# A change to a kernel

A Trainium2 kernel in raw Bass. Each change is traced through the code before it is run; then its result is given, and at the end why.

## The inputs

The reference program's inputs, by name, type and shape:

~~~text
L0_attn_x: float32 [4, 512, 128]
L0_attn_emb_weight: float32 [32, 16]
L0_attn_qkv_w: float32 [3072, 128]
L0_attn_o_w: float32 [128, 1024]
L0_ffn_router_w: float32 [160, 128]
L0_ffn_expert_bias: float32 [160]
L0_ffn_w_gate: float32 [160, 64, 128]
L0_ffn_w_down: float32 [160, 128, 64]
L0_ffn_w_gate_shared: float32 [64, 128]
L0_ffn_w_down_shared: float32 [128, 64]
L0_c: float32 [4, 128]
L0_wmod: float32 [128, 768]
~~~

## The kernel

This version passes the check below. Parts that the changes do not touch are left out, as marked.

~~~python
import math
from contextlib import ExitStack
import numpy as np
import concourse.bass as bass
from concourse import mybir
from concourse.alu_op_type import AluOpType as ALU
F32 = mybir.dt.float32
F32R = mybir.dt.float32r
ACT = mybir.ActivationFunctionType
AX = mybir.AxisListType
P = 128
B, S, D = 4, 512, 128
H, HD = 16, 64
NBUCKET, MAXDIST = 32, 128
E, I, TOPK = 160, 64, 8
ROUTED = 2.5
LN_EPS, SUM_EPS = 1e-5, 1e-9
T = B * S
QT = S // P
NT = T // P
HPAIRS = H // 2
UNITS = 2 * QT
EPAIRS = E // 2
STRIP = 2 * S - P
QKV = 3 * H * HD
HIGH, LOW = 0, 1
PASSES = ((HIGH, HIGH), (HIGH, LOW), (LOW, HIGH))
BANK_PROJ, BANK_S, BANK_T, BANK_O, BANK_Y = 0, 2, 4, 6, 7
BANK_ACC, BANK_G = 0, 4
DEPTH = 4
HALF = T // 2
ROUND = 2 * DEPTH
LAG = 3
def adaln_block(nc, x, emb, qkv_t, o_t, router_t, expert_bias, gate_t_in, down_t, gate_shared_t,
                down_shared_t, c_t, wmod, bucket_onehot, identity, out):
    G = HPAIRS * UNITS
    PAIR_STACKED = 8 * 16
    STACKED = PAIR_STACKED * HPAIRS // 2
    bias_rows = nc.dram_tensor("bias_rows", [H, 2 * S], F32, kind="Internal").ap()
    comb_rows = nc.dram_tensor("comb_rows", [EPAIRS, 2, T], F32, kind="Internal").ap()
    ctx = ExitStack()
    with ctx:
        def sb(name, shape, dt=F32):
            return ctx.enter_context(nc.sbuf_tensor(name, shape, dt))
        def sem(name):
            return ctx.enter_context(nc.semaphore(name))
        ps = ctx.enter_context(nc.psum_tensor("ps", [P, 8, 512], F32))
        ident = sb("ident", [P, P])
        x_all = sb("x_all", [P, B, QT * D])
        wT = sb("wT", [P, 2, QKV], F32R)
        woT = sb("woT", [P, HPAIRS, D])
        hT = sb("hT", [P, B, 2, S], F32R)
        hcur = sb("hcur", [P, 2, S], F32R)
        strips = sb("strips", [P, H * STRIP])
        PT = sb("PT", [P, 2, 2 * QT * S])
        work = PT[:, :, :].rearrange("p a n -> p (a n)")
        qk = sb("qk", [P, 4, S], F32R)
        qkL = qk[:, 0:2, :]
        qkH = qk[:, 2:4, :]
        stack = sb("stack", [P, 2, 2, 2, S], F32R)
        k_low = sb("k_low", [P, 2, S], F32R)
        kLow = (k_low[:, :, :], hT[:, 0, :, :])
        v_sb = sb("v_sb", [P, 2, QT, 4 * HD])
        prob = sb("prob", [P, UNITS, S])
        oT = sb("oT", [P, 2, S])
        yT = sb("yT", [P, S])
        nmax = sb("nmax", [P, UNITS])
        rsum = sb("rsum", [P, UNITS])
        rinv = sb("rinv", [P, UNITS])
        modT = sb("modT", [P, 6, B])
        gate_t = sb("gate_t", [P, 2, B])
        cT = sb("cT", [P, B])
        cS = sb("cS", [P, B])
        stats = sb("stats", [P, NT, 6])
        mv = sb("mv", [P, NT, 2])
        std = sb("std", [P, NT])
        rstd = sb("rstd", [P, NT])
        routerT = sb("routerT", [P, E])
        wgsT = sb("wgsT", [P, I])
        wdsT = sb("wdsT", [I, D])
        ebias = sb("ebias", [P, 2])
        values = v_sb[:, :, :, :].rearrange("p a t n -> p (a t n)")
        onehot = work[0:NBUCKET, 0:2 * S]
        row_sb = work[0:H, 2 * S:4 * S]
        xn = work[:, 2048:4096].rearrange("p (n d) -> p n d", d=D)
        qkv_in = work[:, 4096:4096 + QKV]
        h_full = (prob[:, 0, :], work[:, 4096 + QKV:4096 + QKV + S], work[:, 4096 + QKV + S:8192],
                  prob[:, UNITS - 1, :])
        wmod_sb = strips[:, 0:6 * D]
        emb_sb = strips[0:NBUCKET, 6 * D:6 * D + H]
        strip3 = strips[:, :].rearrange("p (h n) -> p h n", h=H)
        h2 = work[:, 0:2048].rearrange("p (c s) -> p c s", c=B)
        xn2 = work[:, 2048:4096].rearrange("p (n d) -> p n d", d=D)
        top8 = work[:, 6656:6784].rearrange("p (n k) -> p n k", k=TOPK)
        tsum = sb("tsum", [P, 2, NT])
        comb = strips[:, 0:NT * E].rearrange("p (n e) -> p n e", e=E)
        probsT = strips[:, NT * E:NT * E + T]
        probsT2 = strips[0:E - P, NT * E + T:NT * E + 2 * T]
        cb = strips[:, 0:DEPTH * T].rearrange("p (r t) -> p r t", r=DEPTH)
        combT = strips[:, 8192:8192 + T]
        combT2 = strips[0:E - P, 10240:10240 + T]
        w_in = strips[:, 12288:12288 + DEPTH * 2 * P].rearrange("p (r n) -> p r n", r=DEPTH)
        wT_flat = wT[:, :, :].rearrange("p a n -> p (a n)")
        w_parts = wT_flat[:, 0:DEPTH * 4 * P].rearrange("p (r m n) -> p r m n", r=DEPTH, m=2)
        silu = values.rearrange("p (a n) -> p a n", a=2)
        weighted = work[:, 0:4 * HALF].rearrange("p (a n) -> p a n", n=HALF)
        h_high = stack[:, :, :, :, :].rearrange("p a b c s -> p (a b c s)").rearrange("p (a n) -> p a n", n=HALF)
        h_low = wT_flat[:, 2 * HALF:6 * HALF].rearrange("p (a n) -> p a n", n=HALF)
        hw = prob[:, 0:B, :]
        ld = {n: sem("ld_" + n) for n in ("ident", "c", "wmod", "emb", "onehot", "x0", "x", "qkv0", "qkv1", "ow",
                                          "small", "row", "strips0", "strips1", "strips2", "strips3", "strips4", "hcur")}
        sil_done, mod_mm = sem("sil_done"), sem("mod_mm")
        row_mm, row_out = sem("row_mm"), sem("row_out")
        grp_mm, grp_high, grp_used = sem("grp_mm"), sem("grp_high"), sem("grp_used")
        var_done, std_done, xn_done, full_done = sem("var_done"), sem("std_done"), sem("xn_done"), sem("full_done")
        dve_step, s_stats = sem("dve_step"), sem("new_stats")
        w_high, w_split = sem("w_high"), sem("w_split")
        s_qk, s_qkh, s_qkl = sem("qk_projected"), sem("qk_high"), sem("qk_low")
        s_stack = [sem("stack_even"), sem("stack_odd")]
        s_s, s_ttr, s_exp, s_t = sem("scores"), sem("biased"), sem("exped"), sem("transposed")
        s_ca, s_cd = sem("copied_by_act"), sem("copied_by_dve")
        s_v, s_vc, s_pv = sem("v_projected"), sem("v_copied"), sem("pv_done")
        s_rinv, s_prob, s_o = sem("sums_inverted"), sem("normalised"), sem("o_copied")
        s_ymm, s_yg, s_ytr, s_x2 = sem("y_added"), sem("y_gated"), sem("y_transposed"), sem("x_updated")
        s_comb_late, s_first_rows = sem("combine_late"), sem("first_rows_loaded")
        s_back, s_kept = sem("probs_transposed"), sem("top_kept")
        s_lg, s_sig, s_comb, s_ctr, s_cev, s_cst = (sem("logits"), sem("sigmoid"), sem("combine"),
                                                    sem("comb_transposed"), sem("comb_copied"), sem("comb_stored"))
        s_sg, s_ss, s_sd = sem("shared_gate"), sem("shared_silu"), sem("shared_down")
        s_wi = [sem(f"weights_loaded{r}") for r in range(DEPTH)]
        s_cb = [sem(f"rows_loaded{r}") for r in range(DEPTH)]
        s_wh, s_w = sem("weights_high"), sem("weights_split")
        s_g, s_silu, s_mul, s_d = sem("gated"), sem("silu_done"), sem("weighted"), sem("down_done")
        s_hh, s_hl = sem("weighted_high"), sem("weighted_low")
        s_z, s_ztr, s_fin, s_out = sem("z_done"), sem("z_transposed"), sem("final"), sem("stored")
        QKV_STEPS = (0, 2, 4, 1, 3, 5)
        FIRST_ORDER = (0, 3, 1, 2)
        FIRST_BANKS = (BANK_S, BANK_O, BANK_Y, BANK_T + 1)
        STRIP_PARTS = (0, 2, 4, 8, 12)
        X2_AHEAD = 1
        def copied(b, g):
            return (s_ca if g % 2 == 0 else s_cd), b * (G // 2) + (g // 2 + 1)
        def copy_unit(copy, n, u):
            head, qt = divmod(u, QT)
            dst = PT[:, n % 2, head * QT * S:(head + 1) * QT * S].rearrange("p (k s) -> p k s", s=S)
            return copy(dst[:, :, qt * P:(qt + 1) * P],
                        ps[:, BANK_T + u % 2, :].rearrange("p (k s) -> p k s", s=P))
        LOGITS = (BANK_PROJ, BANK_S, BANK_PROJ, BANK_S)
        PROBS = (BANK_O, BANK_T, BANK_O, BANK_T)
        COMBS = (BANK_S, BANK_S, BANK_O, BANK_T)
        apart = sem("apart")
        block = ctx.enter_context(nc.Block())
        @block.sync
        def _(sp):
            def load_x(batches, name):
                sp.dma_start(x_all[:, batches, :].rearrange("p b (t d) -> p b t d", d=D),
                             x[batches].rearrange("b (t p) d -> p b t d", p=P)).then_inc(ld[name], 16)
            def load_qkv(part):
                sp.dma_start(qkv_in.rearrange("p (n c) -> p n c", n=3)[:, :, part * 512:(part + 1) * 512],
                             qkv_t.rearrange("p (n c) -> p n c", n=3)[:, :, part * 512:(part + 1) * 512]
                             ).then_inc(ld[f"qkv{part}"], 16)
            load_x(slice(0, 1), "x0")
            sp.dma_start(emb_sb, emb).then_inc(ld["emb"], 16)
            sp.dma_start(onehot, bucket_onehot).then_inc(ld["onehot"], 16)
            sp.dma_start(cT[:, :], c_t).then_inc(ld["c"], 16)
            sp.dma_start(wmod_sb, wmod).then_inc(ld["wmod"], 16)
            sp.dma_start(ident[:, :], identity).then_inc(ld["ident"], 16)
            load_qkv(0)
            load_x(slice(1, B), "x")
            sp.wait_ge(row_out, 2)
            sp.dma_start(bias_rows, row_sb).then_inc(ld["row"], 16)
            sp.wait_ge(ld["row"], 16)
            sp.wait_ge(mod_mm, 1)
            def load_strips(k):
                first, end = (STRIP_PARTS + (H,))[k:k + 2]
                src = bass.AP(bias_rows.tensor, first * 2 * S, [[1, P], [2 * S, end - first], [1, STRIP]])
                sp.dma_start(strip3[:, first:end, :], src).then_inc(ld[f"strips{k}"], 16)
            load_strips(0)
            load_qkv(1)
            def stack_pair(b, n):
                par = n % 2
                if n >= 2:
                    sp.wait_ge(s_s, b * G + UNITS * (n - 1))
                    sp.sem_inc(apart, 1)
                projected = b * HPAIRS + (n + 1)
                halves = ((0, slice(0, HD), slice(HD, P)), (1, slice(HD, P), slice(0, HD)))
                sp.wait_ge(s_qkh, projected)
                sp.sem_inc(apart, 1)
                for head, own, _ in halves:
                    sp.dma_start(stack[own, par, head, :, :].bitcast(F32),
                                 qkH[own, :, :].bitcast(F32)).then_inc(s_stack[par], 16)
                sp.wait_ge(s_qkl, projected)
                sp.sem_inc(apart, 1)
                for head, own, other in halves:
                    sp.dma_start(stack[other, par, head, :, :].bitcast(F32),
                                 qk[own, 0:4:3, :].bitcast(F32)).then_inc(s_stack[par], 16)
                    sp.dma_start(kLow[par][own, head, :].bitcast(F32),
                                 qkL[own, 1, :].bitcast(F32)).then_inc(s_stack[par], 16)
                    sp.dma_start(kLow[par][other, head, :].bitcast(F32),
                                 qkL[own, 1, :].bitcast(F32)).then_inc(s_stack[par], 16)
            stack_pair(0, 0)
            load_strips(1)
            sp.dma_start(woT[:, :, :], o_t.rearrange("(n p) d -> p n d", p=P)).then_inc(ld["ow"], 16)
            stack_pair(0, 1)
            load_strips(2)
            load_strips(3)
            stack_pair(0, 2)
            load_strips(4)
            stack_pair(0, 3)
            sp.dma_start(routerT[:, :], router_t).then_inc(ld["small"], 16)
            sp.dma_start(wgsT[:, :], gate_shared_t).then_inc(ld["small"], 16)
            sp.dma_start(wdsT[:, :], down_shared_t).then_inc(ld["small"], 16)
            sp.dma_start(ebias[:, 0:1], expert_bias[0:P, :]).then_inc(ld["small"], 16)
            sp.dma_start(ebias[0:E - P, 1:2], expert_bias[P:E, :]).then_inc(ld["small"], 16)
            for b in range(B - 1):
                for n in range(2, HPAIRS + 2):
                    if n == HPAIRS - 2:
                        sp.wait_ge(s_v, b * HPAIRS + HPAIRS)
                        sp.sem_inc(apart, 1)
                        sp.dma_start(hcur[:, :, :].bitcast(F32), hT[:, bass.ds(b + 1, 1), :, :].rearrange(
                            "p o l s -> p (o l) s").bitcast(F32)).then_inc(ld["hcur"], 16)
                    stack_pair(b, n + 2)
            for n in range(2, HPAIRS - 2):
                stack_pair(B - 1, n + 2)
            def load_weights(i, r):
                at = i * (DEPTH * P) + r * P
                sp.dma_start(w_in[:, r, 0:P], gate_t_in[:, bass.ds(at, P)]).then_inc(s_wi[r], 16)
                sp.dma_start(w_in[:, r, P:2 * P], down_t[bass.ds(at, P), :]).then_inc(s_wi[r], 16)
            def load_rows(i, r, tokens=slice(0, T), loaded=None):
                for half in range(2):
                    row = comb_rows[bass.ds(i * DEPTH + r, 1), half, tokens]
                    sp.dma_start(cb[half * I:(half + 1) * I, r, tokens], row.broadcast_to(
                        [I, tokens.stop - tokens.start])).then_inc(loaded or s_cb[r], 16)
            sp.wait_ge(s_ttr, B * G)
            for r in range(DEPTH):
                load_weights(0, r)
            flat = comb_rows.rearrange("n two t -> (n two) t")
            for b in range(B):
                sp.wait_ge(s_cev, 2 * (b + 1))
                sp.dma_start(flat[0:P, b * S:(b + 1) * S], combT[:, b * S:(b + 1) * S]).then_inc(s_cst, 16)
                sp.dma_start(flat[P:E, b * S:(b + 1) * S], combT2[:, b * S:(b + 1) * S]).then_inc(s_cst, 16)
                if b == 1:
                    sp.wait_ge(s_cst, 64)
                    load_rows(0, 0, slice(0, HALF), s_first_rows)
            sp.wait_ge(s_cst, 32 * B)
            load_rows(0, 0, slice(HALF, T))
            for r in range(1, DEPTH):
                load_rows(0, r)
            with sp.Fori(0, EPAIRS // DEPTH - 1) as i:
                for r in range(DEPTH):
                    sp.wait_ge(s_w, i * DEPTH + (r + 1))
                    sp.sem_inc(apart, 1)
                    load_weights(i + 1, r)
                    sp.wait_ge(s_mul, i * ROUND + 2 * (r + 1))
                    sp.sem_inc(apart, 1)
                    load_rows(i + 1, r)
            for b in range(B):
# ... lines 258 to 262 left out
        def _(pe):
# ... lines 264 to 275 left out
            def transpose_first(b):
                pe.wait_ge(xn_done, b + 1)
                for t in range(QT):
                    last = nc.tensor.transpose(ps[:, FIRST_BANKS[b], t * P:(t + 1) * P], xn[:, QT * b + t, :],
                                               ident[:, :])
                last.then_inc(grp_mm, 1)
# ... lines 282 to 295 left out
            def project_v(b, i):
                half, hp = i % 2, 2 * (i // 2) % HPAIRS
                pe.wait_ge(s_qkl, b * HPAIRS + max(i + 1, 2))
                for t in (2 * half, 2 * half + 1):
                    for k, (a, m) in enumerate(PASSES):
                        last = nc.tensor.matmul(
                            ps[:, BANK_PROJ + half, (t % 2) * 256:(t % 2 + 1) * 256],
                            hcur[:, a, t * P:(t + 1) * P],
                            wT[:, m, 2 * H * HD + hp * P:2 * H * HD + (hp + 2) * P],
                            start=k == 0, stop=k == 2)
                last.then_inc(s_v, 1)
            def scores(b, n, u):
                head, qt = divmod(u, QT)
                par, g = n % 2, n * UNITS + u
                if u == 0:
                    pe.wait_ge(s_stack[par], b * STACKED + PAIR_STACKED * (n // 2 + 1))
                if g >= 2:
                    pe.wait_ge(s_ttr, b * G + (g - 1))
                nc.tensor.matmul(ps[:, BANK_S + g % 2, :], stack[:, par, head, 0, qt * P:(qt + 1) * P],
                                 stack[:, par, head, 1, :], start=True, stop=False)
                nc.tensor.matmul(ps[:, BANK_S + g % 2, :], stack[:, par, head, 0, qt * P:(qt + 1) * P],
                                 kLow[par][:, head, :], start=False, stop=True).then_inc(s_s, 1)
            def transpose_probs(b, n, u):
                g = UNITS * n + u
                pe.wait_ge(s_prob, b * G + (g + 1))
                if g >= 2:
                    pe.wait_ge(*copied(b, g - 2))
                for kb in range(QT):
                    last = nc.tensor.transpose(ps[:, BANK_T + u % 2, kb * P:(kb + 1) * P],
                                               prob[:, u, kb * P:(kb + 1) * P], ident[:, :])
                last.then_inc(s_t, 1)
            def attend(b, n, kb):
                if kb == 0:
                    for unit in (UNITS - 2, UNITS - 1):
                        pe.wait_ge(*copied(b, UNITS * n + unit))
                    pe.wait_ge(s_vc, b * HPAIRS + (2 * (n // 2) + 2))
                    if n >= 1:
# ... lines 333 to 341 left out
            def project_out(b, n):
                hp = n % HPAIRS
                pe.wait_ge(s_o, b * HPAIRS + (n + 1))
                if hp == 0:
                    pe.wait_ge(s_x2, b + (n // HPAIRS + X2_AHEAD))
                nc.tensor.matmul(ps[:, BANK_Y, :], woT[:, hp, :], oT[:, n % 2, :], start=hp == 0,
                                 stop=hp == HPAIRS - 1, skip_group_check=True).then_inc(s_ymm, 1)
            def transpose_y(b):
                pe.wait_ge(s_yg, b + 1)
                for t in range(QT):
                    last = nc.tensor.transpose(ps[:, BANK_Y, t * P:(t + 1) * P], yT[:, t * P:(t + 1) * P], ident[:, :])
                last.then_inc(s_ytr, 1)
# ... lines 354 to 417 left out
            def transpose_normed(b):
                pe.wait_ge(xn_done, B + b + 1)
                for t in range(QT):
                    last = nc.tensor.transpose(ps[:, BANK_S + b, t * P:(t + 1) * P], xn2[:, QT * b + t, :], ident[:, :])
                last.then_inc(grp_mm, 1)
            def logits(b):
                pe.wait_ge(full_done, B + max(b, 1) + 1)
                if b >= 2:
                    pe.wait_ge(s_sig, 2 * (b - 1))
                nc.tensor.matmul(ps[:, LOGITS[b], :], routerT[:, 0:P], h2[:, b, :], start=True,
                                 stop=True).then_inc(s_lg, 1)
                nc.tensor.matmul(ps[0:E - P, LOGITS[b] + 1, :], routerT[:, P:E], h2[:, b, :], start=True,
                                 stop=True).then_inc(s_lg, 1)
            def transpose_sigmoids(b):
                pe.wait_ge(s_sig, 2 * (b + 1))
                if b >= 2:
                    pe.wait_ge(s_kept, b - 1)
                if b == 1:
                    pe.wait_ge(full_done, 2 * B)
                for t in range(QT):
                    at = ps[:, PROBS[b] + t // 2, (t % 2) * E:(t % 2 + 1) * E]
                    n = b * S + t * P
                    nc.tensor.transpose(at[:, 0:P], probsT[:, n:n + P], ident[:, :])
                    last = nc.tensor.transpose(at[:, P:E], probsT2[:, n:n + P], ident[0:E - P, 0:E - P])
                last.then_inc(s_back, 1)
# ... lines 443 to 471 left out
            def shared_gate(b):
                pe.wait_ge(s_sig, 2 * (2 + (b >= 2) + 1))
                nc.tensor.matmul(ps[0:I, BANK_ACC + b, :], wgsT[:, :], h2[:, b, :], start=True,
                                 stop=True).then_inc(s_sg, 1)
# ... lines 476 to 480 left out
            def shared_down(b):
                pe.wait_ge(s_ss, b + 1)
                return nc.tensor.matmul(ps[:, BANK_ACC + b, :], wdsT[:, :], hw[0:I, b, :], start=True, stop=False,
                                        skip_group_check=True)
# ... lines 485 to 493 left out
            def product(bank, weights, rows, start, stop):
                for k, (a, m) in enumerate(PASSES):
                    for c in range(2):
                        last = nc.tensor.matmul(ps[:, bank + c, :], weights(a), rows(m, c), start=start and k == 0,
                                                stop=stop and k == 2, skip_group_check=True)
                return last
            def gate(i, k):
                r, half = divmod(k, 2)
                return product(BANK_G + 2 * half, lambda a: w_parts[:, r, a, 0:P],
                               lambda m, c: hT[:, 2 * half + c, m, :], True, True)
            def down(k, stop):
                k = k % ROUND
                r, half = divmod(k, 2)
                ring = (h_high, h_low)
                return product(BANK_ACC + 2 * half, lambda a: w_parts[:, r, a, P:2 * P],
                               lambda m, c: ring[m][:, k % 4, c * S:(c + 1) * S], False, stop)
            def round_of(i, first):
                for k in range(ROUND):
                    r, half = divmod(k, 2)
                    if half == 0:
                        pe.wait_ge(s_w, i * DEPTH + (r + 1))
                    if not (first and k < 2):
                        pe.wait_ge(s_silu, i * ROUND + (k - 1))
                    gate(i, k).then_inc(s_g, 1)
                    if not (first and k < LAG):
                        pe.wait_ge(s_hl, i * ROUND + (k + 1 - LAG))
                        down(k - LAG, False).then_inc(s_d, 1)
# ... lines 521 to 538 left out
        def _(act):
            act.wait_ge(ld["c"], 16)
            nc.scalar.activation(cS[:, :], cT[:, :], ACT.Silu).then_inc(sil_done, 1)
            def deviation(tiles, count):
                act.wait_ge(var_done, count)
                nc.scalar.activation(std[:, tiles], mv[:, tiles, 1], ACT.Sqrt).then_inc(std_done, 1)
            def qkv_high(part):
                act.wait_ge(ld[f"qkv{part}"], 16)
                for k in QKV_STEPS[3 * part:3 * part + 3]:
                    nc.scalar.mul(wT[:, HIGH, k * 512:(k + 1) * 512], qkv_in[:, k * 512:(k + 1) * 512],
                                  HD ** -0.5 if k < 2 else 1.0).then_inc(w_high, 1)
            def first_high(n):
                b = FIRST_ORDER[n]
                act.wait_ge(full_done, n + 1)
                nc.scalar.copy(hcur[:, HIGH, :] if b == 0 else hT[:, b, HIGH, :], h_full[b]).then_inc(grp_high, 1)
# ... lines 554 to 559 left out
            def qk_high(b, n):
                act.wait_ge(s_qk, b * HPAIRS + (n + 1))
                if n >= 1:
                    act.wait_ge(s_stack[(n - 1) % 2], b * STACKED + PAIR_STACKED * ((n - 1) // 2 + 1))
                nc.scalar.copy(qkH[:, :, :], ps[:, BANK_PROJ:BANK_PROJ + 2, :]).then_inc(s_qkh, 1)
            def exponential(b, n, u):
                act.wait_ge(s_ttr, b * G + (UNITS * n + u + 1))
                nc.scalar.activation(prob[:, u, :], prob[:, u, :], ACT.Exp, bias=nmax[:, u:u + 1],
                                     scale=-1.0, accum_out=rsum[:, u:u + 1]).then_inc(s_exp, 1)
            def copy_probs(b, n, u):
                act.wait_ge(s_t, b * G + (UNITS * n + u + 1))
                if u == 0 and n >= 2:
                    act.wait_ge(s_pv, b * HPAIRS + (n - 1))
                copy_unit(nc.scalar.copy, n, u).then_inc(s_ca, 1)
            def copy_v(b, i):
                act.wait_ge(s_v, b * HPAIRS + (i + 1))
                half = i % 2
                nc.scalar.copy(v_sb[:, (i // 2) % 2, 2 * half:2 * half + 2, :].rearrange("p t n -> p (t n)"),
                               ps[:, BANK_PROJ + half, :]).then_inc(s_vc, 1)
            def pair(b, n, final=False):
                exponential(b, n, 0)
                exponential(b, n, 1)
                if n == 0:
                    qk_high(b, 1)
                if n >= 1:
                    copy_probs(b, n - 1, 4)
                exponential(b, n, 2)
                exponential(b, n, 3)
                if n == 0:
                    copy_v(b, 0)
                if not (final and n >= HPAIRS - 1):
                    copy_v(b, n + 1)
                if n >= 1:
                    copy_probs(b, n - 1, 6)
                exponential(b, n, 4)
                exponential(b, n, 5)
                if n == 0:
                    first_high(2)
                    first_high(3)
                copy_probs(b, n, 0)
                exponential(b, n, 6)
                exponential(b, n, 7)
                if not (final and n >= HPAIRS - 2):
                    qk_high(b, n + 2)
                copy_probs(b, n, 2)
            qk_high(0, 0)
            deviation(slice(QT, NT), 2)
            qkv_high(1)
            nc.scalar.activation(cS[:, 0:1], cT[:, 0:1], ACT.Exp)
            first_high(1)
            pair(0, 0)
            pair(0, 1)
            for b in range(B - 1):
                for n in range(2, HPAIRS + 2):
                    pair(b, n)
            for n in range(2, HPAIRS):
                pair(B - 1, n, True)
            copy_probs(B - 1, HPAIRS - 1, 4)
            copy_probs(B - 1, HPAIRS - 1, 6)
            deviation(slice(0, NT), 3)
            nc.scalar.activation(cS[:, 0:1], cT[:, 0:1], ACT.Sigmoid)
            def modulate(b):
                act.wait_ge(grp_mm, B + b + 1)
                nc.scalar.activation(h2[:, b, :], ps[:, BANK_S + b, :], ACT.Identity, bias=modT[:, 3, b:b + 1],
                                     scale=modT[:, 4, b:b + 1]).then_inc(full_done, 1)
            def sigmoids(b):
                for part, (rows, to) in enumerate(((slice(0, P), probsT), (slice(0, E - P), probsT2))):
                    act.wait_ge(s_lg, 2 * b + part + 1)
                    nc.scalar.activation(to[:, b * S:(b + 1) * S], ps[rows, LOGITS[b] + part, :], ACT.Sigmoid,
                                         bias=ebias[rows, part:part + 1]).then_inc(s_sig, 1)
            modulate(0)
            modulate(1)
            sigmoids(0)
            modulate(2)
            modulate(3)
            for b in range(1, B):
                sigmoids(b)
                nc.scalar.copy(hT[:, b - 1, HIGH, :], h2[:, b - 1, :]).then_inc(grp_high, 1)
            nc.scalar.copy(hT[:, B - 1, HIGH, :], h2[:, B - 1, :]).then_inc(grp_high, 1)
            def scale_comb(b):
                act.wait_ge(s_kept, b + 1)
                for t in range(QT * b, QT * (b + 1)):
                    last = nc.scalar.activation(comb[:, t, :], comb[:, t, :], ACT.Copy, scale=tsum[:, 1, t:t + 1])
                last.then_inc(s_comb, 1)
            def copy_comb(b):
                act.wait_ge(s_ctr, b + 1)
                bank = COMBS[b]
                nc.scalar.copy(combT[:, b * S:(b + 1) * S], ps[:, bank, :]).then_inc(s_cev, 1)
                nc.scalar.copy(combT2[:, b * S:(b + 1) * S], ps[0:E - P, bank + 1, :]).then_inc(s_cev, 1)
            for b in range(B):
                act.wait_ge(s_sg, b + 1)
                nc.scalar.activation(hw[0:I, b, :], ps[0:I, BANK_ACC + b, :], ACT.Silu).then_inc(s_ss, 1)
            scale_comb(0)
            scale_comb(1)
            for b in range(B):
                copy_comb(b)
            def weights_high(i, r):
                act.wait_ge(s_wi[r], i * 32 + 32)
                nc.scalar.copy(w_parts[:, r, HIGH, :], w_in[:, r, :]).then_inc(s_wh, 1)
            def product_high(i, k):
                act.wait_ge(s_mul, i * ROUND + (k + 1))
                nc.scalar.copy(h_high[:, k % 4, :], weighted[:, k % 4, :]).then_inc(s_hh, 1)
            def round_of(i, first, final):
                for k in range(ROUND):
                    r, half = divmod(k, 2)
                    act.wait_ge(s_g, i * ROUND + (k + 1))
                    if not (first and k < 2):
                        act.wait_ge(s_mul, i * ROUND + (k - 1))
                    nc.scalar.activation(silu[:, k % 2, :], ps[:, BANK_G + 2 * half:BANK_G + 2 * half + 2, :].rearrange(
                        "p c s -> p (c s)"), ACT.Silu).then_inc(s_silu, 1)
                    if not (first and k == 0):
                        product_high(i, k - 1)
                    if half == 1 and not (final and r >= DEPTH - 2):
                        weights_high(i + (r + 2) // DEPTH, (r + 2) % DEPTH)
            rounds = EPAIRS // DEPTH
            weights_high(0, 0)
            weights_high(0, 1)
            round_of(0, True, False)
            with act.Fori(1, rounds - 1) as i:
                round_of(i, False, False)
            round_of(rounds - 1, False, True)
            product_high(rounds, -1)
            for b in range(B):
                act.wait_ge(s_d, rounds * ROUND - (b < 2))
                nc.scalar.activation(hw[:, b, :], ps[:, BANK_ACC + b, :], ACT.Copy,
                                     scale=modT[:, 5, b:b + 1]).then_inc(s_z, 1)
        @block.gpsimd
        def _(pool):
            def normalise(b, n, u):
                if u % 2 == 0:
                    pool.wait_ge(s_rinv, b * (G // 2) + (UNITS * n + u) // 2 + 1)
                nc.gpsimd.tensor_scalar(prob[:, u, :], prob[:, u, :], rinv[:, u:u + 1], None,
                                        ALU.mult).then_inc(s_prob, 1)
            for b in range(B):
                for n in range(HPAIRS):
                    for u in range(UNITS):
                        normalise(b, n, u)
        @block.vector
        def _(dve):
            steps = [0]
            def then(ins):
                steps[0] += 1
                ins.then_inc(dve_step, 1)
                dve.wait_ge(dve_step, steps[0])
            def statistics(b):
                for t in range(QT):
                    last = nc.vector.bn_stats(stats[:, QT * b + t, :], x_all[:, b, t * D:(t + 1) * D])
                then(last)
                for t in range(QT):
                    last = nc.vector.bn_aggr(mv[:, QT * b + t, :], stats[:, QT * b + t, :])
                return last
            def add_eps(tiles):
                nc.vector.tensor_scalar_add(mv[:, tiles, 1], mv[:, tiles, 1], LN_EPS).then_inc(var_done, 1)
            def invert_deviation(tiles, count):
                dve.wait_ge(std_done, count)
                then(nc.vector.reciprocal(rstd[:, tiles], std[:, tiles]))
            def norm(b, dst):
                for n in range(QT * b, QT * (b + 1)):
                    last = nc.vector.tensor_scalar(dst[:, n, :], x_all[:, b, (n % QT) * D:(n % QT + 1) * D],
                                                   mv[:, n, 0:1], rstd[:, n:n + 1], ALU.subtract, ALU.mult)
                last.then_inc(xn_done, 1)
            def qkv_low(n):
                k = QKV_STEPS[n]
                dve.wait_ge(w_high, n + 1)
                nc.vector.scalar_tensor_tensor(
                    out=wT[:, LOW, k * 512:(k + 1) * 512], in0=qkv_in[:, k * 512:(k + 1) * 512],
                    scalar=HD ** -0.5 if k < 2 else 1.0, in1=wT[:, HIGH, k * 512:(k + 1) * 512].bitcast(F32),
                    op0=ALU.mult, op1=ALU.subtract).then_inc(w_split, 1)
            def modulate(n):
                b = FIRST_ORDER[n]
                dve.wait_ge(grp_mm, b + 1)
                nc.vector.tensor_scalar(h_full[b], ps[:, FIRST_BANKS[b], :], modT[:, 1, b:b + 1], modT[:, 0, b:b + 1],
                                        ALU.mult, ALU.add).then_inc(full_done, 1)
            def modulated_low(n, dst, src):
                dve.wait_ge(grp_high, n + 1)
                nc.vector.tensor_tensor(dst[:, LOW, :], src, dst[:, HIGH, :].bitcast(F32),
                                        ALU.subtract).then_inc(grp_used, 1)
            def first_low(n):
                b = FIRST_ORDER[n]
                modulated_low(n, hcur if b == 0 else hT[:, b, :, :], h_full[b])
            def sign_gates():
                for j in (2, 5):
                    then(nc.vector.tensor_scalar(gate_t[:, 0, :], modT[:, j, :], 0.0, 2.0, ALU.is_ge, ALU.mult))
                    then(nc.vector.scalar_tensor_tensor(out=gate_t[:, 1, :], in0=modT[:, j, :], scalar=-1.0,
                                                        in1=modT[:, j, :], op0=ALU.mult, op1=ALU.max))
                    then(nc.vector.tensor_scalar(gate_t[:, 1, :], gate_t[:, 1, :], 0.25, None, ALU.max))
                    then(nc.vector.scalar_tensor_tensor(out=modT[:, j, :], in0=gate_t[:, 0, :], scalar=-1.0,
                                                        in1=gate_t[:, 1, :], op0=ALU.add, op1=ALU.mult))
            dve.wait_ge(ld["x0"], 16)
            then(statistics(0))
            add_eps(slice(0, QT))
            invert_deviation(slice(0, QT), 1)
            norm(0, xn)
            dve.wait_ge(mod_mm, 1)
            then(nc.vector.tensor_copy(modT[:, :, :].rearrange("p j b -> p (j b)"), ps[:, BANK_O, 0:6 * B]))
            for j in (1, 4):
                then(nc.vector.tensor_scalar_add(modT[:, j, :], modT[:, j, :], 1.0))
            modulate(0)
            for n in range(3):
                qkv_low(n)
            first_low(0)
            dve.wait_ge(ld["x"], 16)
            for b in range(1, 3):
                then(statistics(b))
            nc.vector.memset(gate_t[:, 1, 1:2], 0.0).then_inc(s_x2, X2_AHEAD)
            def qk_low(b, n):
                dve.wait_ge(s_qkh, b * HPAIRS + (n + 1))
                nc.vector.tensor_tensor(qkL[:, :, :], ps[:, BANK_PROJ:BANK_PROJ + 2, :],
                                        qkH[:, :, :].bitcast(F32), ALU.subtract).then_inc(s_qkl, 1)
            def add_bias(b, n, u):
                head, qt = divmod(u, QT)
                g = UNITS * n + u
                dve.wait_ge(s_s, b * G + (g + 1))
                if g == UNITS - 1:
                    dve.wait_ge(grp_used, 2)
                if n >= 1:
                    dve.wait_ge(s_t, b * G + (g - UNITS + 1))
                dve.sem_inc(apart, 1)
                if u == 0 and 2 * n in STRIP_PARTS:
                    dve.wait_ge(ld[f"strips{STRIP_PARTS.index(2 * n)}"], 16)
                at = strip3[:, 2 * (n % HPAIRS) + head, qt * P:qt * P + S]
                backwards = bass.AP(at.tensor, at.offset + S - 1, [list(at.ap[0]), [-1, S]])
                nc.vector.tensor_tensor_reduce(out=prob[:, u, :], in0=ps[:, BANK_S + u % 2, :],
                                               in1=backwards, scale=-1.0, scalar=3.0e38,
                                               op0=ALU.add, op1=ALU.min,
                                               accum_out=nmax[:, u:u + 1]).then_inc(s_ttr, 1)
            def copy_probs(b, n, u):
                dve.wait_ge(s_t, b * G + (UNITS * n + u + 1))
                if u == 1 and n >= 2:
                    dve.wait_ge(s_pv, b * HPAIRS + (n - 1))
                copy_unit(nc.vector.tensor_copy, n, u).then_inc(s_cd, 1)
            def invert_sums(b, n, u):
                g = UNITS * n + u
                dve.wait_ge(s_exp, b * G + (g + 2))
                if n >= 1:
                    dve.wait_ge(s_prob, b * G + (g - UNITS + 2))
                nc.vector.reciprocal(rinv[:, u:u + 2], rsum[:, u:u + 2]).then_inc(s_rinv, 1)
            def copy_o(b, n):
                dve.wait_ge(s_pv, b * HPAIRS + (n + 1))
                if n >= 2:
                    dve.wait_ge(s_ymm, b * HPAIRS + (n - 1))
                nc.vector.tensor_copy(oT[:, n % 2, :], ps[:, BANK_O, :]).then_inc(s_o, 1)
            def gate_y(b):
                dve.wait_ge(s_ymm, b * HPAIRS + HPAIRS)
                nc.vector.tensor_scalar(yT[:, :], ps[:, BANK_Y, :], modT[:, 2, bass.ds(b, 1)], None,
                                        ALU.mult).then_inc(s_yg, 1)
            def new_statistics(b):
                dve.wait_ge(s_x2, b + (1 + X2_AHEAD))
                for t in range(QT):
                    last = nc.vector.bn_stats(
                        stats[:, bass.ds(b * QT + t, 1), :].rearrange("p o k -> p (o k)"),
                        x_all[:, bass.ds(b, 1), t * D:(t + 1) * D].rearrange("p o d -> p (o d)"))
                last.then_inc(s_stats, 1)
            def update_x(b):
                dve.wait_ge(s_ytr, b + 1)
                x_b = x_all[:, bass.ds(b, 1), :].rearrange("p o n -> p (o n)")
                nc.vector.tensor_tensor(x_b, x_b, ps[:, BANK_Y, :], ALU.add).then_inc(s_x2, 1)
            def pair(b, n, final=False):
                add_bias(b, n, 0)
                add_bias(b, n, 1)
                if n == 0:
                    first_low(1)
                    qk_low(b, 1)
                if n == 2 and b >= 1:
                    update_x(b - 1)
                    new_statistics(b - 1)
                invert_sums(b, n, 0)
                if n >= 2:
                    copy_o(b, n - 2)
                if n >= 1:
                    copy_probs(b, n - 1, 5)
                add_bias(b, n, 2)
                add_bias(b, n, 3)
                if n == 0:
                    modulate(2)
                    modulate(3)
                invert_sums(b, n, 2)
                if n >= 1:
                    copy_probs(b, n - 1, 7)
                add_bias(b, n, 4)
                add_bias(b, n, 5)
                if n == HPAIRS + 1:
                    gate_y(b)
                if n == 0:
                    qkv_low(3)
                    qkv_low(4)
                    qkv_low(5)
                invert_sums(b, n, 4)
                copy_probs(b, n, 1)
                add_bias(b, n, 6)
                add_bias(b, n, 7)
                if n == 0:
                    first_low(2)
                    first_low(3)
                invert_sums(b, n, 6)
                copy_probs(b, n, 3)
                if not (final and n >= HPAIRS - 2):
                    qk_low(b, n + 2)
            qk_low(0, 0)
            then(statistics(3))
            add_eps(slice(QT, NT))
            invert_deviation(slice(QT, NT), 2)
            for b in range(1, B):
                norm(b, xn)
            modulate(1)
            pair(0, 0)
            pair(0, 1)
            sign_gates()
            for b in range(B - 1):
                for n in range(2, HPAIRS + 2):
                    pair(b, n)
            for n in range(2, HPAIRS):
                pair(B - 1, n, True)
            copy_o(B - 1, HPAIRS - 2)
            copy_probs(B - 1, HPAIRS - 1, 5)
            copy_probs(B - 1, HPAIRS - 1, 7)
            copy_o(B - 1, HPAIRS - 1)
            gate_y(B - 1)
            update_x(B - 1)
            new_statistics(B - 1)
            dve.wait_ge(s_stats, B)
            for n in range(NT):
                last = nc.vector.bn_aggr(mv[:, n, :], stats[:, n, :])
            then(last)
            add_eps(slice(0, NT))
            invert_deviation(slice(0, NT), 3)
            for b in range(B):
                norm(b, xn2)
            def keep_top(b):
                first = QT * b
                tiles = slice(first, first + QT)
                banks = PROBS[b]
                probs = [ps[:, banks + t // 2, (t % 2) * E:(t % 2 + 1) * E] for t in range(QT)]
                dve.wait_ge(s_back, b + 1)
                for t in range(QT):
                    last = nc.vector.max(top8[:, first + t, :], probs[t])
                then(last)
                sums, scales = tsum[:, 0, tiles], tsum[:, 1, tiles]
                def replace(t):
                    return nc.vector.match_replace(comb[:, first + t, :], top8[:, first + t, :], probs[t], 0.0)
                nc.vector.tensor_reduce(sums, top8[:, tiles, :], AX.X, ALU.add).then_inc(dve_step, 1)
                replace(0)
                dve.wait_ge(dve_step, steps[0] + 1)
                nc.vector.tensor_scalar_add(sums, sums, SUM_EPS).then_inc(dve_step, 1)
                replace(1)
                dve.wait_ge(dve_step, steps[0] + 2)
                nc.vector.reciprocal(scales, sums).then_inc(dve_step, 1)
                replace(2)
                dve.wait_ge(dve_step, steps[0] + 3)
                nc.vector.tensor_scalar(scales, scales, ROUTED, None, ALU.mult).then_inc(dve_step, 1)
                steps[0] += 4
                then(replace(3))
                nc.vector.tensor_tensor(comb[:, tiles, :].rearrange("p (k n) e -> p k (n e)", k=2),
                                        ps[:, banks:banks + 2, 0:2 * E],
                                        comb[:, tiles, :].rearrange("p (k n) e -> p k (n e)", k=2),
                                        ALU.subtract).then_inc(s_kept, 1)
            for b in range(B):
                keep_top(b)
            for b in range(2, B):
                dve.wait_ge(s_kept, b + 1)
                for t in range(QT * b, QT * (b + 1)):
                    last = nc.vector.tensor_scalar(comb[:, t, :], comb[:, t, :], tsum[:, 1, t:t + 1], None, ALU.mult)
                last.then_inc(s_comb_late, 1)
            for b in range(B):
                modulated_low(B + b, hT[:, b, :, :], h2[:, b, :])
            def weights_low(i, r):
                dve.wait_ge(s_wh, i * DEPTH + (r + 1))
                nc.vector.tensor_tensor(w_parts[:, r, LOW, :], w_in[:, r, :], w_parts[:, r, HIGH, :].bitcast(F32),
                                        ALU.subtract).then_inc(s_w, 1)
            def product_low(i, k):
                dve.wait_ge(s_hh, i * ROUND + (k + 1))
                nc.vector.tensor_tensor(h_low[:, k % 4, :], weighted[:, k % 4, :], h_high[:, k % 4, :].bitcast(F32),
                                        ALU.subtract).then_inc(s_hl, 1)
            def round_of(i, first, final):
                for k in range(ROUND):
                    r, half = divmod(k, 2)
                    if first and k == 0:
                        dve.wait_ge(s_first_rows, 32)
                    elif half == 0 or (first and k == 1):
                        dve.wait_ge(s_cb[r], i * 32 + 32)
                    dve.wait_ge(s_silu, i * ROUND + (k + 1))
                    if not (first and k < 4):
                        dve.wait_ge(s_hl, i * ROUND + (k - 3))
                    nc.vector.tensor_tensor(weighted[:, k % 4, :], silu[:, k % 2, :],
                                            cb[:, r, half * HALF:(half + 1) * HALF], ALU.mult).then_inc(s_mul, 1)
                    if not (first and k == 0):
                        product_low(i, k - 1)
                    if half == 1 and not (final and r >= DEPTH - 2):
                        weights_low(i + (r + 2) // DEPTH, (r + 2) % DEPTH)
            rounds = EPAIRS // DEPTH
            weights_low(0, 0)
            weights_low(0, 1)
            dve.wait_ge(s_sd, 1)
            round_of(0, True, False)
            with dve.Fori(1, rounds - 1) as i:
                round_of(i, False, False)
            round_of(rounds - 1, False, True)
            product_low(rounds, -1)
            for b in range(B):
                dve.wait_ge(s_ztr, b + 1)
                nc.vector.tensor_tensor(x_all[:, b, :], x_all[:, b, :], ps[:, BANK_G + b % 2, :],
                                        ALU.add).then_inc(s_fin, 1)
def bucket_table():
    half = NBUCKET // 2
    exact = half // 2
    table = np.zeros((NBUCKET, 2 * S), np.float32)
    for col in range(2 * S - 1):
        rel = (S - 1) - col
        n = abs(rel)
        bucket = n
        if n >= exact:
            ratio, bucket = MAXDIST // exact, exact
            while bucket < half - 1 and n ** (half - exact) >= exact ** (half - exact) * ratio ** (bucket + 1 - exact):
                bucket += 1
        table[bucket + (half if rel > 0 else 0), col] = 1.0
    return table
_LAYOUT = {
    "L0_attn_x": None,
    "L0_attn_emb_weight": None,
# ... lines 979 to 989 left out
def kernel(**inputs):
# ... lines 991 to 997 left out
    for name, a in given:
        arrays[f"in_{name}"] = a
        args.append(nc.dram_tensor(f"in_{name}", a.shape, mybir.dt.from_np(a.dtype), kind="ExternalInput").ap())
    out = nc.dram_tensor("out_block", (B, S, D), F32, kind="ExternalOutput").ap()
# ... lines 1002 to 1005 left out
~~~

## The check

Each version is built for the chip and then run in the instruction-level simulator with its race detector on. The run must end, and the outputs must be finite and agree with the reference within bounds. A version can fail by a data race, a semaphore race, a deadlock, NaN or inf, wrong values, a read of memory that it has not written, or a refusal by the build. The simulator fills memory that was never written with NaN and refuses most reads of bytes that still belong to an earlier tile.

## Change 1, to the kernel above

~~~diff
--- before.py
+++ after.py
@@ -67,6 +67,7 @@
         nmax = sb("nmax", [P, UNITS])
         rsum = sb("rsum", [P, UNITS])
         rinv = sb("rinv", [P, UNITS])
+        minus_one = sb("minus_one", [P, 2])
         modT = sb("modT", [P, 6, B])
         gate_t = sb("gate_t", [P, 2, B])
         cT = sb("cT", [P, B])
@@ -120,6 +121,7 @@
         s_s, s_ttr, s_exp, s_t = sem("scores"), sem("biased"), sem("exped"), sem("transposed")
         s_ca, s_cd = sem("copied_by_act"), sem("copied_by_dve")
         s_v, s_vc, s_pv = sem("v_projected"), sem("v_copied"), sem("pv_done")
+        s_exponents = sem("exponents_set")
         s_rinv, s_prob, s_o = sem("sums_inverted"), sem("normalised"), sem("o_copied")
         s_ymm, s_yg, s_ytr, s_x2 = sem("y_added"), sem("y_gated"), sem("y_transposed"), sem("x_updated")
         s_comb_late, s_first_rows = sem("combine_late"), sem("first_rows_loaded")
@@ -686,10 +688,15 @@
         @block.gpsimd
         def _(pool):
             def normalise(b, n, u):
+                g = UNITS * n + u
                 if u % 2 == 0:
-                    pool.wait_ge(s_rinv, b * (G // 2) + (UNITS * n + u) // 2 + 1)
+                    pool.wait_ge(s_exp, b * G + (g + 2))
+                    nc.gpsimd.tensor_tensor(rinv[:, u:u + 2], rsum[:, u:u + 2], minus_one[:, :], ALU.pow).then_inc(s_rinv, 1)
+                    pool.wait_ge(s_rinv, b * (G // 2) + g // 2 + 1)
                 nc.gpsimd.tensor_scalar(prob[:, u, :], prob[:, u, :], rinv[:, u:u + 1], None,
                                         ALU.mult).then_inc(s_prob, 1)
+            nc.gpsimd.memset(minus_one[:, :], -1.0).then_inc(s_exponents, 1)
+            pool.wait_ge(s_exponents, 1)
             for b in range(B):
                 for n in range(HPAIRS):
                     for u in range(UNITS):
@@ -788,12 +795,6 @@
                 if u == 1 and n >= 2:
                     dve.wait_ge(s_pv, b * HPAIRS + (n - 1))
                 copy_unit(nc.vector.tensor_copy, n, u).then_inc(s_cd, 1)
-            def invert_sums(b, n, u):
-                g = UNITS * n + u
-                dve.wait_ge(s_exp, b * G + (g + 2))
-                if n >= 1:
-                    dve.wait_ge(s_prob, b * G + (g - UNITS + 2))
-                nc.vector.reciprocal(rinv[:, u:u + 2], rsum[:, u:u + 2]).then_inc(s_rinv, 1)
             def copy_o(b, n):
                 dve.wait_ge(s_pv, b * HPAIRS + (n + 1))
                 if n >= 2:
@@ -823,7 +824,6 @@
                 if n == 2 and b >= 1:
                     update_x(b - 1)
                     new_statistics(b - 1)
-                invert_sums(b, n, 0)
                 if n >= 2:
                     copy_o(b, n - 2)
                 if n >= 1:
@@ -833,7 +833,6 @@
                 if n == 0:
                     modulate(2)
                     modulate(3)
-                invert_sums(b, n, 2)
                 if n >= 1:
                     copy_probs(b, n - 1, 7)
                 add_bias(b, n, 4)
@@ -844,14 +843,12 @@
                     qkv_low(3)
                     qkv_low(4)
                     qkv_low(5)
-                invert_sums(b, n, 4)
                 copy_probs(b, n, 1)
                 add_bias(b, n, 6)
                 add_bias(b, n, 7)
                 if n == 0:
                     first_low(2)
                     first_low(3)
-                invert_sums(b, n, 6)
                 copy_probs(b, n, 3)
                 if not (final and n >= HPAIRS - 2):
                     qk_low(b, n + 2)
~~~

### Trace

1. The diff, in order.
- Hunk 1 adds `minus_one`, SBUF, [128, 2] fp32, 8 bytes per partition.
- Hunk 2 adds the semaphore `s_exponents`.
- Hunk 3 changes `normalise` on GpSimd. At even `u` it waits `s_exp`, computes `rinv[:, u:u+2]` from `rsum[:, u:u+2]` and `minus_one` with `ALU.pow`, increments `s_rinv`, then waits `s_rinv`. A memset of `minus_one` with its wait precedes the loops.
- Hunk 4 removes `invert_sums` on VectorE with its waits on `s_exp` and `s_prob`.
- Hunks 5 to 8 remove its four calls in `pair`.

2. Space. Large buffers in bytes per partition: ident 512, x_all 8192, wT 24576, woT 4096, hT 16384, hcur 4096, strips 57344, PT 32768, qk 8192, stack 16384, k_low 4096, v_sb 8192, prob 16384, oT 4096, yT 2048. These give 207360. The small ones (nmax, rsum, rinv 96; modT 96; gate_t 32; cT and cS 32; stats 384; mv 128; std and rstd 128; routerT 640; wgsT 256; wdsT 512; ebias 8; tsum 128) add 2440, for 209800. The Trainium skill's SBUF page gives about 208 KiB usable, 212992 bytes. Eight more bytes, even padded to 32, leave about 3,000 bytes.

3. Is the new operand set legal on GpSimd? All three operands of `nc.gpsimd.tensor_tensor(rinv..., rsum..., minus_one..., ALU.pow)` are SBUF, fp32, [128, 2], element-aligned; no PSUM is touched. Whether `pow` is admitted for two tensors on this engine the Trainium skill does not say. No printed line contradicts it, so a small risk stays open. Numerically, a positive sum to the power -1 is its reciprocal, and the sum contains the exponential of the row's own maximum, so it is not zero.

4. Who writes `minus_one`? `nc.gpsimd.memset(minus_one[:, :], -1.0).then_inc(s_exponents, 1)` followed by `pool.wait_ge(s_exponents, 1)`, before the first pow. Both columns and all partitions are covered.

5. Counts, with G = 64 and G // 2 = 32. First trip b=0, n=0, u=0: g=0, wait `s_exp` 2, pow raises `s_rinv` to 1, wait 1. Then u=2: `s_exp` 4, `s_rinv` 2. Middle trip b=1, n=3, u=4: g=28, `s_exp` 94, `s_rinv` 32+14+1 = 47; pows before it are 32+14 = 46, so its own makes 47. Last trip b=3, n=7, u=6: g=62, `s_exp` 256, `s_rinv` 96+31+1 = 128. ACT issues 256 exponentials in all and 128 pows exist. Only GpSimd now increments and waits on `s_rinv`, so no other increment can satisfy the wait.

6. Does the pow read finished sums, and does normalise read finished exponentials? `exponential` attaches `.then_inc(s_exp, 1)` to the activation that writes both `prob[:, u, :]` and `rsum[:, u:u + 1]`. Count g+2 covers units u and u+1. The wait on `s_rinv` then sits between the pow and the `tensor_scalar` using `rinv`, so the same-engine read after write is closed too.

7. Can the pow overwrite `rinv` while the previous pair's normalise still reads it? The removed `dve.wait_ge(s_prob, b * G + (g - UNITS + 2))` guarded that. Take b=0, n=1, u=0, g=8: the pow waits `s_exp` 10; exponential (1,1) waits `s_ttr` 10; its add_bias has g=9 and waits `s_t` 9-8+1 = 2; the transpose of unit 1 waits `s_prob` 2. That is normalise (0,1), the last reader of `rinv[:, 0:2]`. The order survives by that chain. In later batches VectorE's n runs to 9 with b one lower: b=0, n=8, u=1 has g=65 and waits `s_t` 58, which is unit (7,1), so the chain holds across batches.

8. Can ACT overwrite `rsum` or VectorE overwrite `nmax` and `prob` too early? add_bias of the next n waits `s_t` for the same u, hence `s_prob` for it. That normalise comes after the `s_rinv` wait, hence after the pow that read both sums, which in turn followed both exponentials. Closed for even and odd u.

9. The old chain to `s_prob` ran through VectorE at `invert_sums`; it now runs through `s_ttr`, earlier in VectorE's order. Which VectorE accesses between the two could become unordered? In `pair(0, 0)` these are `first_low(1)`, `qk_low(0, 1)`, `modulate(2)`, `modulate(3)`, `qkv_low(3..5)` and `first_low(2)`, `first_low(3)`.
- `qkv_low` reads work columns 4096 to 7168. They are overwritten first by `copy_probs(0, 1, 0)` on ACT, which waits `s_t` 9, then `s_prob` 9, `s_exp` 10, `s_ttr` 10. That is add_bias (1,1), issued after all of `pair(0, 0)`; the PSUM page calls the VectorE queue strict FIFO.
- `first_low(2)` and `first_low(3)` read columns 7168 to 8192, overwritten by units 4 to 7 of n=1, whose chain passes `s_ttr` 14 or later.
- `first_low(1)` reads `prob[:, 7, :]`; add_bias 7 waits `grp_used` 2.

10. PSUM banks for the same accesses. `modulate(1)` reads bank 5 before `pair(0, 0)`, and the first transpose into bank 5 needs `s_prob` 2, so `s_ttr` 2. `modulate(2)` and `modulate(3)` read banks 6 and 7. The first `attend` waits for copied unit 7, which VectorE makes in `pair(0, 1)`; bank 7 waits `s_o` from VectorE later still. The inner waits of `attend` and `project_qk` are partly left out and are not relied on.

11. VectorE instructions that now stand side by side. `update_x` to `new_statistics` has its `s_x2` wait; `copy_o` waits `s_pv` and `s_ymm`; each `copy_probs` waits `s_t`. `gate_y` reads `modT` after the waits inside `sign_gates`. None took its operand's readiness from the removed `s_exp` wait.

12. Can it deadlock? GpSimd waits `s_exp` g+2, the same event VectorE waited on. ACT needs only `s_ttr` for those, and add_bias only `s_s` and the previous n's `s_t`. VectorE loses a wait, so no cycle is formed: for n=0 the pow needs add_bias 0 and 1, which come before `copy_probs(b, n, 1)`.

13. Weighing. Counts, reuse and the rerouted order all close. The riskiest new access is the pow's overwrite of `rinv`, closed by `dve.wait_ge(s_t, b * G + (g - UNITS + 1))` behind `s_exp`. What remains is the build's acceptance of a two-tensor `pow` on GpSimd. The forecast is a pass.

Verdict before the run: it passes the check (chance of passing: 85 in 100).

### Result

The version passed the check. It also gave the right result on a Trainium2 chip.

## Why change 1 passed

A near version failed with a semaphore race:

~~~text
SemaphoreRace: SP (I-67) increments semaphore 187:apart from 1 to 2 and is not ordered after Pool (I-5654)'s wait for it >= 1, which can be met by Pool (I-5652) (incremented it to 1) and also by this update: on hardware the wait may pass after either.
~~~

From that version to this one:

~~~diff
--- before.py
+++ after.py
@@ -122,4 +122,5 @@
         s_ca, s_cd = sem("copied_by_act"), sem("copied_by_dve")
         s_v, s_vc, s_pv = sem("v_projected"), sem("v_copied"), sem("pv_done")
+        s_exponents = sem("exponents_set")
         s_rinv, s_prob, s_o = sem("sums_inverted"), sem("normalised"), sem("o_copied")
         s_ymm, s_yg, s_ytr, s_x2 = sem("y_added"), sem("y_gated"), sem("y_transposed"), sem("x_updated")
@@ -695,6 +696,6 @@
                 nc.gpsimd.tensor_scalar(prob[:, u, :], prob[:, u, :], rinv[:, u:u + 1], None,
                                         ALU.mult).then_inc(s_prob, 1)
-            nc.gpsimd.memset(minus_one[:, :], -1.0).then_inc(apart, 1)
-            pool.wait_ge(apart, 1)
+            nc.gpsimd.memset(minus_one[:, :], -1.0).then_inc(s_exponents, 1)
+            pool.wait_ge(s_exponents, 1)
             for b in range(B):
                 for n in range(HPAIRS):
~~~

The place most open to failure is the ordering of the memset before the first pow. In this version `nc.gpsimd.memset(minus_one[:, :], -1.0).then_inc(s_exponents, 1)` is the only printed increment of `s_exponents`. `pool.wait_ge(s_exponents, 1)` can therefore pass only once the constants are written.

The near version used `apart` in both lines. SP and VectorE also raise that semaphore, with `sp.sem_inc(apart, 1)` in `stack_pair` and `dve.sem_inc(apart, 1)` in `add_bias`. The message says that Pool I-5654's wait for >= 1 can be met by Pool I-5652 or by SP I-67. I-5652 is likely the memset, and I-67 likely the first `sem_inc` of `stack_pair`. On hardware SP's increment could thus release the wait with `minus_one` not yet written; that outcome is not run.

The deciding rule behind the message: an increment that a `>=` wait does not count, but that can also help meet it, must be ordered after the wait or after the increments that the wait counts.

Reuse of `rinv` also holds without the removed `s_prob` wait. `dve.wait_ge(s_t, b * G + (g - UNITS + 1))` in `add_bias` orders the next pow behind the previous `normalise` through `s_prob`, `s_t`, `s_ttr` and `s_exp`.

The trace in hindsight. Steps 4 and 7 decided it: the memset's own wait, and the `s_prob` to `s_exp` chain. Step 4 did not say that no other instruction raises `s_exponents`, the point the near version turns on.

Step 1 is false in "Hunks 5 to 8 remove its four calls": the diff has seven hunks, and hunk 7 removes two calls. Step 12 is false in "add_bias only `s_s` and the previous n's `s_t`": it also waits `grp_used` 2 at g = 7 and the `strips` loads. The `grp_used` wait needs no GpSimd. `load_strips(4)` does: it follows `stack_pair(0, 2)`, whose `s_qkl` wait is met by `qk_low(0, 2)`, issued after `copy_probs(0, 0, 3)` and so after GpSimd's work on units of n = 0. `add_bias` waits for that load only at n = 6, so no cycle forms and the finding stands.

The byte total and the counts 94, 47, 256 and 128 recount correctly. The pass and the chip run settle step 3's doubt about `ALU.pow`. Step 10 set aside the left-out parts of `attend` and `project_qk`.

To carry over. When work moves to another engine with a new constant guarded by a semaphore, list every increment of that semaphore on all engines and check that each one the wait does not count is ordered after the wait or after the constant's write. For each removed wait, trace which remaining chain still orders the reuse of the buffer.
